# A change to a kernel

A Trainium2 kernel in raw Bass. Each change is traced through the code before it is run; then its result is given, and at the end why.

## The inputs

The reference program's inputs, by name, type and shape:

~~~text
x: float32 [32, 128, 512]
ctx_512: float32 [32, 128, 128]
g_xattn: float32 [1]
g_ffn: float32 [1]
L0_ffn_Wr: float32 [512, 7]
L0_ffn_br: float32 [7]
L0_ffn_gate_bias: float32 [7]
L0_ffn_Wup: float32 [7, 512, 512]
L0_ffn_bup: float32 [7, 512]
L0_ffn_Wgate: float32 [7, 512, 512]
L0_ffn_bgate: float32 [7, 512]
L0_ffn_Wdown: float32 [7, 512, 512]
L0_ffn_bdown: float32 [7, 512]
L0_ffn_Wsu: float32 [512, 512]
L0_ffn_bsu: float32 [512]
L0_ffn_Wsg: float32 [512, 512]
L0_ffn_bsg: float32 [512]
L0_ffn_Wsd: float32 [512, 512]
L0_ffn_bsd: float32 [512]
~~~

## The kernel

This version passes the check below. Parts that the changes do not touch are left out, as marked.

~~~python
import concourse.bass as bass
from concourse import mybir
from contextlib import ExitStack
import numpy as np
F32 = mybir.dt.float32
F16 = mybir.dt.float16
I32 = mybir.dt.int32
ALU = mybir.AluOpType
ACT = mybir.ActivationFunctionType
AX = mybir.AxisListType
P = 128
NB = 32
HID = 512
KT = HID // P
CTX = 128
NH = 32
NKV = 8
D = HID // NH
UNITS = 4
HPU = NH // UNITS
BLK = NH // 2
E_R = 7
E_ALL = 8
TT = 256
EPS = 1e-5
WS = 64.0
BIG = 3.0e38
SLOT_TILES = NB * P * 2 // TT + E_R - 1
SH_TILES = NB * P // TT
SH_A = SH_TILES // 2
N_TILES = SLOT_TILES + SH_TILES
SH_B0 = SH_A + SLOT_TILES
R_COLS = SLOT_TILES * TT // P
EARLY = NB * SH_A // SH_TILES
SB = 4
XC = 8
ROOTS = (0, 1)
def need(eng, sem, value):
    if isinstance(value, int) and value <= 0:
        return
    eng.wait_ge(sem, value)
def program(nc, a, out):
    ctx = ExitStack()
    phase = ExitStack()
    with ctx:
        def sb(name, shape, dt, where=ctx):
            return where.enter_context(nc.sbuf_tensor(name, shape, dt))
        def sem(name):
            return ctx.enter_context(nc.semaphore(name))
        wsc = nc.dram_tensor("wsc", (E_ALL * KT, 3, P, 2 * HID), F16, kind="Internal").ap()
        xnd = nc.dram_tensor("xnd", (NB * P, 2 * HID), F16, kind="Internal").ap()
        idd = nc.dram_tensor("idd", (R_COLS * P, 1), F32, kind="Internal").ap()
        ysl = nc.dram_tensor("ysl", (SH_B0 * TT, HID), F32, kind="Internal").ap()
        X = sb("X", [P, NB, HID], F32)
        id16 = sb("id16", [P, P], F16)
        id32 = sb("id32", [P, P], F32)
        tri = sb("tri", [P, P], F16)
        one16 = sb("one16", [P, P], F16)
        gts = sb("gts", [P, 2], F32)
        tg = sb("tg", [P, 2], F32)
        st1 = sb("st1", [P, NB, 6], F32)
        mv1 = sb("mv1", [P, NB, 2], F32)
        ln = sb("ln", [P, 6, NB], F32)
        ln2 = sb("ln2", [P, 6, NB], F32)
        st2 = sb("st2", [P, NB, 6], F32)
        mv2 = sb("mv2", [P, NB, 2], F32)
        eps = sb("eps", [P, 1], F32)
        wr32 = sb("wr32", [P, KT, E_R], F32)
        wrs = sb("wrs", [P, 2, KT, E_R], F16)
        brb = sb("brb", [P, E_R], F32)
        gbb = sb("gbb", [P, E_R], F32)
        idx = sb("idx", [P, R_COLS], I32)
        pos = sb("pos", [P, NB, 2], I32)
        prb = sb("prb", [P, 2, NB], F32)
        etab = sb("etab", [P, N_TILES], I32)
        chg = sb("chg", [P, N_TILES], I32)
        tok = sb("tok", [P, NB], F32)
        idr = sb("idr", [R_COLS, P], F32)
        rpos = sb("rpos", [P, NB, 2], I32)
        sct = sb("sct", [P, 2, SB, 2], I32)
        stk = sb("stk", [P, 2, SB], F32)
        def sa(name, shape, dt):
            return sb(name, shape, dt, phase)
        C = sa("C", [P, NB, NKV * D], F32)
        xn32 = sa("xn32", [P, 2, HID], F32)
        qcat = sa("qcat", [P, 2, NH, 4, D], F16)
        kcat = sa("kcat", [P, 4, NKV, 2, 4, D], F16)
        qT = sa("qT", [P, 2, BLK, P], F16)
        kT = sa("kT", [P, 2, NKV, P], F16)
        negm = sa("negm", [P, 2, 2, BLK // 2], F16)
        negT = sa("negT", [BLK, 2, P], F16)
        Pt = sa("Pt", [P, 2, HPU, P], F32)
        Ps = sa("Ps", [P, 2, 2, HPU, P], F16)
        rec = sa("rec", [P, 2, NH // 2], F32)
        att = sa("att", [P, 2, HID], F32)
        wst = sa("wst", [P, 2, 3, HID], F32)
        whl = sa("whl", [P, 2, 3, 2, HID], F16)
        x2n = sa("x2n", [P, 4, HID], F32)
        xhl = sa("xhl", [P, 4, 2, HID], F16)
        xhT = sa("xhT", [P, 2, 2 * KT, P], F16)
        gate = sa("gate", [P, NB, 8], F32)
        bia = sa("bia", [P, NB, 8], F32)
        oh = sa("oh", [P, 2, NB, 8], F32)
        r1 = sa("r1", [P, NB, 8], F32)
        r2 = sa("r2", [P, NB, 8], F32)
        r3 = sa("r3", [P, NB, 8], F32)
        msum = sa("msum", [P, NB, 8], F16)
        mx = sa("mx", [P, NB], F32)
        rev8 = sa("rev8", [P, 8], F32)
        sel = sa("sel", [P, 2, NB], F32)
        ex = sa("ex", [P, 2, NB], F32)
        e8 = sa("e8", [P, 6, 8], F32)
        i8 = sa("i8", [P, 2, 8], I32)
        it = sa("it", [P, SLOT_TILES], F32)
        ef = sa("ef", [P, 2, SLOT_TILES], F32)
        phase.close()
        wb = sb("wb", [P, 2, 3, KT, 2, HID], F16)
        bb = sb("bb", [P, 2, 2, KT], F32)
        bd = sb("bd", [P, 2, HID], F32)
        xs = sb("xs", [P, 2, 2, 2 * HID], F16)
        xT = sb("xT", [P, 2, 2, KT, TT], F16)
        u32 = sb("u32", [P, 2, KT, TT], F32)
        uhl = sb("uhl", [P, 2, KT, TT], F16)
        sl = sb("sl", [P, KT, TT], F32)
        g32 = sb("g32", [P, KT, TT], F32)
        ghl = sb("ghl", [P, 2, KT, TT], F16)
        ixr = sb("ixr", [P, 2, 2], I32)
        ixf = sb("ixf", [P, 4, 2], I32)
        yb = sb("yb", [P, 2, 2, HID], F32)
        yg = sb("yg", [P, 4, 2, HID], F32)
        ys = sb("ys", [P, 2, HID], F32)
        ob = sb("ob", [P, 4, HID], F32)
        PS = [ctx.enter_context(nc.psum_tensor(f"PS{i}", [P, 2, 512], F32)) for i in range(4)]
        S = {}
        for n in ("const_in wr_in id0 id_ready ones_ready vone tanh_done tg_free var1 std1 ln1_ready chain chainp "
                  "xn_ready kh_ready qh_ready k_split v_ready q_split tk_done tq0_done tq1_done kT_ready qT0_ready qT1_ready "
                  "plo_g plo_v m_done max_done negx_done negT_ready t_done exp_done pv_done att_ready x1_ready rec_done st2_ready "
                  "w64_ready whi_ready wlo_ready "
                  "var2 std2 ln2_ready x2n_ready x2h_ready x2l_ready t2_done x2T_ready gate_done wrs_ready wrh_ready "
                  "rt_mask rt_cnt rt_sel rt_exp rt_pos rt_etab idz id_scat id_load idT idx_ready phaseC "
                  "xt_done xTa_ready xTv_ready l1_done l2_done l3_done u_ready uh_ready ul_ready s_ready g_ready gh_ready gl_ready y_ready "
                  "ix_ready sct_ready cx").split():
            S[n] = sem(n)
        neg_in = [sem(f"neg_in{j}") for j in range(2)]
        x_in = [sem(f"x_in{c}") for c in range(XC)]
        c_in = [sem(f"c_in{c}") for c in range(2)]
        w_in = [sem(f"w_in{j}") for j in range(2)]
        w_out = [sem(f"w_out{j}") for j in range(2)]
        x2_out = [sem(f"x2_out{j}") for j in range(4)]
        wl_in = [[sem(f"wl_in{l}{j}") for j in range(2)] for l in range(3)]
        bi_in = [sem(f"bi_in{j}") for j in range(2)]
        xs_in = [sem(f"xs_in{j}") for j in range(2)]
        xg_in = [sem(f"xg_in{j}") for j in range(2)]
        y_out = [sem(f"y_out{j}") for j in range(2)]
        scat = [sem(f"scat{j}") for j in range(2)]
        yg_in = [sem(f"yg_in{j}") for j in range(4)]
        ys_in = [sem(f"ys_in{j}") for j in range(2)]
        cmb = [sem(f"cmb{j}") for j in range(4)]
        o_out = [sem(f"o_out{j}") for j in range(4)]
        block = ctx.enter_context(nc.Block())
        Mb, Tb = PS[0], PS[1]
        Rb = PS[2]
        Ob = PS[3]
        Rb16 = [Rb[:, j, :].bitcast(F16).rearrange("p (n c) -> p n c", c=P) for j in range(2)]
        Obv = [Ob[:, j, 0:(NH // 2) * (D + 1)].rearrange("p (h c) -> p h c", c=D + 1) for j in range(2)]
        NT = [Ob[0:BLK, j, 384:384 + P // 2].bitcast(F16) for j in range(2)]
        LG = PS[0][:, 0, 0:NB * 8].rearrange("p (b e) -> p b e", e=8)
        def over_batches(eng, body):
            body(0, 0, 0)
            body(0, 1, 1)
            with eng.Fori(0, (NB - 4) // 4) as i:
                for k in range(4):
                    body(2 * i + 1 + k // 2, k % 2, (k + 2) % 4)
            body(NB // 2 - 1, 0, NB % 4 + 2)
            body(NB // 2 - 1, 1, NB % 4 + 3)
        def follow(half, par, quad, n):
            b = par + n
            if isinstance(half, int) and 2 * half + b >= NB:
                return None
            return half + b // 2, b % 2, (quad + n) % 4
        def number(half, par):
            return 2 * half + par
        def loads(half):
            if isinstance(half, int):
                return min(max(1, half - SH_A // 2 + 2), SLOT_TILES // 2 + 2)
            return half - SH_A // 2 + 2
        def tokens(half, shared=None):
            if shared is None:
                shared = not SH_A // 2 <= half < SH_B0 // 2
            if not shared:
                return xg_in, 32 * (half - SH_A // 2 + 1)
            late = isinstance(half, int) and half < SH_A // 2 or shared == "early"
            return xs_in, 32 * (half + 1 if late else half - SLOT_TILES // 2 + 1)
        def over_tiles(tile):
            first, second = SH_A // 2, SH_B0 // 2
            peeled = [0], [first - 1], [second - 1, second], [N_TILES // 2 - 1]
            loops = [(lambda h: 1, lambda h: tokens(h, "early")), (loads, lambda h: tokens(h, False)),
                     (lambda h: loads(N_TILES), lambda h: tokens(h, "late"))]
            for n, halves in enumerate(peeled):
                for half in halves:
                    for par in range(2):
                        tile(half, par, loads, tokens)
                if n < 3:
                    yield halves[-1] + 1, peeled[n + 1][0], *loops[n]
        @block.sync
        def _(sp):
            def load_w(b, par):
                sp.dma_start(wst[:, par, :, :], a["wall"][b]).then_inc(w_in[par], 16)
            xv = a["x"].rearrange("b p d -> p b d")
            n = NB // XC
            for c in range(XC):
                sp.dma_start(X[:, c * n:(c + 1) * n, :], xv[:, c * n:(c + 1) * n, :]).then_inc(x_in[c], 16)
                if c < 2:
                    cs = slice(0, n) if c == 0 else slice(n, NB)
                    sp.dma_start(C[:, cs, :], a["ctx"].rearrange("b t d -> t b d")[:, cs, :]).then_inc(c_in[c], 16)
                if c == 0:
                    load_w(0, 0)
                    load_w(1, 1)
                    sp.dma_start(gts[:, 0:1], a["g_xattn"].unsqueeze(0).to_broadcast([P, 1])).then_inc(S["const_in"], 16)
                    sp.dma_start(gts[:, 1:2], a["g_ffn"].unsqueeze(0).to_broadcast([P, 1])).then_inc(S["const_in"], 16)
                    sp.dma_start(brb[:, :], a["br"].unsqueeze(0).to_broadcast([P, E_R])).then_inc(S["const_in"], 16)
                    sp.dma_start(gbb[:, :], a["gbias"].unsqueeze(0).to_broadcast([P, E_R])).then_inc(S["const_in"], 16)
                    sp.dma_start(wr32[:, :, :], a["wr"].rearrange("(k p) e -> p k e", p=P)).then_inc(S["wr_in"], 16)
            def neg_rows(half, par, pair):
                sp.wait_ge(S["negT_ready"], 2 * number(half, par) + pair + 1)
                sp.dma_start(qT[3 * D::64, par, BLK // 2 * pair:BLK // 2 * (pair + 1), :],
                             negT[:, pair, :]).then_inc(neg_in[pair], 16)
            def store_w(half, par, last):
                b = number(half, par)
                sp.wait_ge(S["wlo_ready"], b + 1)
                sp.dma_start(wsc[bass.ds(b, 1)].rearrange("o l p r -> (o p) l r"),
                             whl[:, par, :, :, :].rearrange("p l h c -> p l (h c)")).then_inc(w_out[par], 16)
                if not last:
                    load_w(b + 2, par)
            neg_rows(0, 0, 0)
            def body(half, par, quad):
                nx = follow(half, par, quad, 1)
                neg_rows(half, par, 1)
                if not (isinstance(half, int) and number(half, par) == 0):
                    pv = (half - 1, 1) if par == 0 else (half, 0)
                    store_w(*pv, nx is None)
                if nx is not None:
                    neg_rows(*nx[:2], 0)
# ... lines 244 to 254 left out
            def expert(i):
                return sp.value_load(etab[0:1, bass.ds(i, 1)], min_val=0, max_val=E_ALL - 1)
            def other(i):
                return {"cond": sp.value_load(chg[0:1, bass.ds(i, 1)], min_val=0, max_val=1)}
            def load_layer(l, e, par, cond):
                sp.dma_start(wb[:, par, l, :, :, :].rearrange("p k h c -> p k (h c)"),
                             wsc.rearrange("(e k) l p r -> e l p k r", k=KT)[bass.ds(e, 1), l].rearrange("o p k r -> (o p) k r"), **cond).then_inc(wl_in[l][par], 16)
            def load_bias(e, par, cond):
                sp.dma_start(bb[:, par, :, :].rearrange("p l k -> p (l k)"),
                             a["bcol"][bass.ds(e, 1)].rearrange("o p r -> (o p) r"), **cond).then_inc(bi_in[par], 16)
                sp.dma_start(bd[:, par, :], a["bdown"][bass.ds(e, 1), :].to_broadcast([P, HID]), **cond).then_inc(bi_in[par], 16)
            def store_y(i, par):
                sp.wait_ge(S["y_ready"], 2 * i + 2)
                sp.dma_start(ysl[bass.ds(i * TT, TT), :].rearrange("(t p) c -> p t c", p=P), yb[:, par, :, :]).then_inc(y_out[par], 16)
            def load_x(i, par, b):
                need(sp, S["xt_done"], 2 * i - 2)
                for t in range(2):
                    sp.dma_start(xs[:, par, t, :], xnd[bass.ds((b + t) * P, P), :]).then_inc(xs_in[par], 16)
# ... lines 273 to 300 left out
            def yes(i):
                return always
# ... lines 303 to 312 left out
            def early_rows(n):
                for k in range(2):
                    need(sp, cmb[k], n)
                    sp.dma_start(ys[:, k, :], ysl[bass.ds((2 * n + k) * P, P), :]).then_inc(ys_in[k], 16)
            def puts(n):
                for slot in range(4):
                    sp.wait_ge(cmb[slot], n + 1)
                    b = 2 * n + slot % 2 + (EARLY if slot >= 2 else 0)
                    sp.dma_start(out[bass.ds(b, 1)].rearrange("o p c -> (o p) c"), ob[:, slot, :]).then_inc(o_out[slot], 16)
# ... lines 322 to 324 left out
            def late(j, par, more):
                if more:
                    load_x(SH_B0 + j + 2, par, EARLY + 2 * j + 4)
                puts(j - 1)
                early_rows(j)
# ... lines 330 to 338 left out
        def _(g):
            cp = [0]
            def link(ins):
                cp[0] += 1
                ins.then_inc(S["chainp"], 1)
                g.wait_ge(S["chainp"], cp[0])
# ... lines 345 to 349 left out
            g.wait_ge(S["id_ready"], 2)
            g.tensor_copy(id16[:, :], id32[:, :]).then_inc(S["id_ready"], 1)
            g.affine_select(out=tri[:, :], in_=one16[:, :], compare_op=ALU.is_gt, fill=0.0, base=0,
                            pattern=[[1, P]], channel_multiplier=-1).then_inc(S["id_ready"], 1)
# ... lines 354 to 367 left out
            def split_kq(half, par, quad):
                b = 2 * half + par
                g.wait_ge(S["kh_ready"], b + 1)
                cv = C[:, bass.ds(b, 1), :].rearrange("p o (h d) -> p (o h) d", d=D)
                g.tensor_tensor(kcat[:, quad, :, :, 1, :], cv.unsqueeze(2).to_broadcast([P, NKV, 2, D]),
                                kcat[:, quad, :, :, 0, :], ALU.subtract).then_inc(S["k_split"], 1)
                g.wait_ge(S["qh_ready"], b + 1)
                g.wait_ge(S["xn_ready"], b + 1)
                g.tensor_tensor(qcat[:, par, :, 0, :], xn32[:, par, :].rearrange("p (h d) -> p h d", d=D),
                                qcat[:, par, :, 1, :], ALU.subtract).then_inc(S["q_split"], 1)
            def low_p(half, par, u):
                g.wait_ge(S["exp_done"], 2 * (UNITS * (2 * half + par) + u + 1))
                g.tensor_tensor(Ps[:, u % 2, 1, :, :], Pt[:, u % 2, :, :], Ps[:, u % 2, 0, :, :], ALU.subtract).then_inc(S["plo_g"], 1)
            def residual(half, par):
                b = 2 * half + par
                g.wait_ge(S["att_ready"], 2 * b + 2)
                xv = X[:, bass.ds(b, 1), :].rearrange("p o c -> p (o c)")
                g.tensor_tensor(xv, xv, att[:, par, :], ALU.add).then_inc(S["x1_ready"], 1)
            def weights_lo(half, par):
                b = 2 * half + par
                g.wait_ge(S["whi_ready"], b + 1)
                g.tensor_tensor(whl[:, par, :, 1, :], wst[:, par, :, :], whl[:, par, :, 0, :], ALU.subtract).then_inc(S["wlo_ready"], 1)
# ... lines 390 to 393 left out
            def body(half, par, quad):
                if not (isinstance(half, int) and number(half, par) == 0):
                    residual(*((half - 1, 1) if par == 0 else (half, 0)))
                low_p(half, par, 1)
                after = follow(half, par, quad, 2)
                if after is not None:
                    split_kq(*after)
                low_p(half, par, 3)
                weights_lo(half, par)
            over_batches(g, body)
            residual(NB // 2 - 1, 1)
            def low2(i):
                for k in range(4):
                    g.wait_ge(S["x2n_ready"], 4 * i + k + 1)
                    g.wait_ge(S["x2h_ready"], 4 * i + k + 1)
                    g.tensor_tensor(xhl[:, k, 1, :], x2n[:, k, :], xhl[:, k, 0, :], ALU.subtract).then_inc(S["x2l_ready"], 1)
# ... lines 410 to 437 left out
            def gather(i, par):
                g.wait_ge(S["xt_done"], 2 * i - 2)
                g.nop(nofuse=True)
                g.tensor_copy(ixr[:, par, :], idx[:, bass.ds(2 * (i - SH_A), 2)]).then_inc(S["ix_ready"], 1)
                g.wait_ge(S["ix_ready"], i - SH_A + 1)
                g.nop(nofuse=True)
                for t in range(2):
                    g.indirect_dma_start(out=xs[:, par, t, :], out_offset=None, in_=xnd,
                                         in_offset=bass.IndirectOffsetOnAxis(ap=ixr[:, par, t:t + 1], axis=0)).then_inc(xg_in[par], 16)
# ... lines 447 to 451 left out
            def fetch(n):
                for slot in range(4):
                    b = 2 * n + slot % 2 + (EARLY if slot >= 2 else 0)
                    if not isinstance(n, int):
                        g.wait_ge(cmb[slot], n)
                        g.nop(nofuse=True)
# ... lines 458 to 467 left out
        def _(act):
# ... lines 469 to 471 left out
            def root1(n, bs):
                act.wait_ge(S["var1"], n)
                act.activation(ln[:, 2, bs], mv1[:, bs, 1], ACT.Sqrt, bias=eps[:, 0:1]).then_inc(S["std1"], 1)
# ... lines 475 to 479 left out
            def high(half, par, quad):
                b = 2 * half + par
                need(act, S["pv_done"], UNITS * (b - 3))
                cv = C[:, bass.ds(b, 1), :].rearrange("p o (h d) -> p (o h) d", d=D)
                for dup in range(2):
                    ins = act.activation(kcat[:, quad, :, dup, 0:3:2, :], cv.unsqueeze(2).to_broadcast([P, NKV, 2, D]), ACT.Copy)
                ins.then_inc(S["kh_ready"], 1)
                need(act, S["tq1_done"], b - 1)
                act.activation(qcat[:, par, :, 1:3, :], X[:, bass.ds(b, 1), :].rearrange("p o (h d) -> p (o h) d", d=D).unsqueeze(2).to_broadcast([P, NH, 2, D]),
                               ACT.Identity, bias=ln[:, 1, bass.ds(b, 1)], scale=ln[:, 0, bass.ds(b, 1)]).then_inc(S["qh_ready"], 1)
            def evac_q0(half, par):
                b = 2 * half + par
                act.wait_ge(S["tq0_done"], b + 1)
                act.activation(qT[:, par, 0:8, :], Rb16[1], ACT.Copy).then_inc(S["qT0_ready"], 1)
            def exps(half, par, u):
                n = UNITS * (2 * half + par) + u
                need(act, S["pv_done"], n - 1)
                for odd in range(2):
                    act.wait_ge(S["t_done"], 2 * n + odd + 1)
                    heads = slice(odd * 4, odd * 4 + 4)
                    act.activation(Ps[:, u % 2, 0, heads, :].rearrange("p h s -> p (h s)"), Tb[:, odd, :], ACT.Exp, scale=float(D) ** -0.5)
                    act.activation(Pt[:, u % 2, heads, :].rearrange("p h s -> p (h s)"), Tb[:, odd, :], ACT.Exp, scale=float(D) ** -0.5).then_inc(S["exp_done"], 1)
            def weights_hi(half, par):
                b = 2 * half + par
                act.wait_ge(S["w64_ready"], b + 1)
                if not (isinstance(b, int) and b < 2):
                    act.wait_ge(w_out[par], 16 * half)
                act.activation(whl[:, par, :, 0, :], wst[:, par, :, :], ACT.Copy).then_inc(S["whi_ready"], 1)
# ... lines 508 to 510 left out
            def body(half, par, quad):
# ... lines 512 to 516 left out
                exps(half, par, 1)
                if isinstance(half, int) and (half, par) == ROOTS:
                    root1(2, slice(NB // XC, NB))
                    act.wait_ge(S["ln1_ready"], 2)
# ... lines 521 to 530 left out
            def norm2(i, first):
                for k in range(4):
                    b = 4 * i + k
                    if not first:
                        act.wait_ge(S["t2_done"], b - 3)
                        act.wait_ge(x2_out[k], 16 * i)
                    act.activation(xhl[:, k, 0, :], X[:, bass.ds(b, 1), :].rearrange("p o c -> p (o c)"),
                                   ACT.Identity, bias=ln2[:, 1, bass.ds(b, 1)], scale=ln2[:, 0, bass.ds(b, 1)]).then_inc(S["x2h_ready"], 1)
# ... lines 539 to 544 left out
            def evac_x(i, par):
                act.wait_ge(S["xt_done"], 2 * i + 1)
                need(act, S["l1_done"], 2 * i - 2)
                act.activation(xT[:, par, :, :, 0:P], PS[3][:, 0, :].bitcast(F16).rearrange("p (h k c) -> p h k c", h=2, k=KT),
                               ACT.Copy).then_inc(S["xTa_ready"], 1)
            def up_out(i, par, n_loads):
                for hf in range(2):
                    act.wait_ge(S["l1_done"], 2 * i + hf + 1)
                    if hf == 0:
                        act.wait_ge(bi_in[par], 32 * n_loads)
                        need(act, S["g_ready"], 2 * i - 2)
                    for m in range(2 * hf, 2 * hf + 2):
                        ins = act.activation(u32[:, par, m, :], PS[0][:, hf, bass.ds((m % 2) * TT, TT)], ACT.Identity,
                                             bias=bb[:, par, 0, m:m + 1], scale=1.0 / WS)
                    ins.then_inc(S["u_ready"], 2 // 2)
            def gate_out(i, par):
                for hf in range(2):
                    act.wait_ge(S["l2_done"], 2 * i + hf + 1)
                    need(act, S["g_ready"], 2 * i - 1 + hf)
                    for m in range(2 * hf, 2 * hf + 2):
                        ins = act.activation(sl[:, m, :], PS[1][:, hf, bass.ds((m % 2) * TT, TT)], ACT.Silu,
                                             bias=bb[:, par, 1, m:m + 1], scale=1.0 / WS)
                    ins.then_inc(S["s_ready"], 1)
            evac_x(0, 0)
            up_out(0, 0, 1)
            def tile(half, par, loads_of, tokens_of):
                i = 2 * half + par
                last = isinstance(i, int) and i == N_TILES - 1
                if not last:
                    evac_x(i + 1, 1 - par)
                gate_out(i, par)
                if not last:
                    up_out(i + 1, 1 - par, loads_of(half + par))
# ... lines 578 to 582 left out
        def _(v):
            cv = [0]
            def link(ins):
                cv[0] += 1
                ins.then_inc(S["chain"], 1)
                v.wait_ge(S["chain"], cv[0])
# ... lines 589 to 591 left out
            def stats1(c):
                v.wait_ge(x_in[c], 16)
                for b in range(c * n, (c + 1) * n):
                    ins = v.bn_stats(st1[:, b, :], X[:, b, :])
                link(ins)
                for b in range(c * n, (c + 1) * n):
                    ins = v.bn_aggr(mv1[:, b, :], st1[:, b, :])
                return ins
            def rstd(mv, t, bs):
                link(v.reciprocal(t[:, 3, bs], t[:, 2, bs]))
                link(v.tensor_scalar(t[:, 4, bs], mv[:, bs, 1], EPS, None, ALU.add))
                link(v.tensor_tensor(t[:, 4, bs], t[:, 4, bs], t[:, 3, bs], ALU.mult))
                link(v.tensor_tensor(t[:, 4, bs], t[:, 4, bs], t[:, 3, bs], ALU.mult))
                link(v.tensor_scalar(t[:, 4, bs], t[:, 4, bs], -0.5, 1.5, ALU.mult, ALU.add))
                link(v.tensor_tensor(t[:, 0, bs], t[:, 4, bs], t[:, 3, bs], ALU.mult))
                return v.scalar_tensor_tensor(out=t[:, 1, bs], in0=mv[:, bs, 0], scalar=-1.0, in1=t[:, 0, bs], op0=ALU.mult, op1=ALU.mult)
# ... lines 608 to 626 left out
            def norm1(half, par):
                b = 2 * half + par
                need(v, S["q_split"], b - 1)
                v.tensor_scalar(xn32[:, par, :], X[:, bass.ds(b, 1), :].rearrange("p o c -> p (o c)"), ln[:, 0, bass.ds(b, 1)],
                                ln[:, 1, bass.ds(b, 1)], ALU.mult, ALU.add).then_inc(S["xn_ready"], 1)
            def evac_k(half, par):
                b = 2 * half + par
                v.wait_ge(S["tk_done"], b + 1)
                v.tensor_copy(kT[:, par, :, :], Rb16[0]).then_inc(S["kT_ready"], 1)
            def evac_q1(half, par):
                b = 2 * half + par
                v.wait_ge(S["tq1_done"], b + 1)
                v.tensor_copy(qT[:, par, 8:16, :], Rb16[0]).then_inc(S["qT1_ready"], 1)
            def maxes(half, par, u):
                b = number(half, par)
                if u % 2 == 0:
                    need(v, S["negx_done"], 2 * b - 1 + u // 2)
                for odd in range(2):
                    v.wait_ge(S["m_done"], 2 * (UNITS * b + u) + odd + 1)
                    v.tensor_reduce(negm[:, u // 2, odd, u % 2 * 4:u % 2 * 4 + 4], Mb[:, odd, :].rearrange("p (j t) -> p j t", t=CTX),
                                    AX.X, ALU.max, negate=True).then_inc(S["max_done"], 1)
            def evac_neg(half, par, pair):
                b = number(half, par)
                v.wait_ge(S["negx_done"], 2 * b + pair + 1)
                need(v, neg_in[pair], 16 * b)
                v.tensor_copy(negT[:, pair, :], NT[pair]).then_inc(S["negT_ready"], 1)
            def low_p(half, par, u):
                v.wait_ge(S["exp_done"], 2 * (UNITS * (2 * half + par) + u + 1))
                v.tensor_tensor(Ps[:, u % 2, 1, :, :], Pt[:, u % 2, :, :], Ps[:, u % 2, 0, :, :], ALU.subtract).then_inc(S["plo_v"], 1)
            def normalise(half, par, hf):
                b = 2 * half + par
                v.wait_ge(S["pv_done"], UNITS * b + 2 * hf + 2)
                v.reciprocal(rec[:, hf, :], Obv[hf][:, :, D]).then_inc(S["rec_done"], 1)
                v.wait_ge(S["rec_done"], 4 * b + 2 * hf + 1)
                v.tensor_scalar(rec[:, hf, :], rec[:, hf, :], tg[:, 0:1], None, ALU.mult).then_inc(S["rec_done"], 1)
                v.wait_ge(S["rec_done"], 4 * b + 2 * hf + 2)
                need(v, S["x1_ready"], b - 1)
                v.tensor_tensor(att[:, par, hf * 256:(hf + 1) * 256].rearrange("p (h d) -> p h d", d=D), Obv[hf][:, :, 0:D],
                                rec[:, hf, :].unsqueeze(2).to_broadcast([P, NH // 2, D]), ALU.mult).then_inc(S["att_ready"], 1)
            def stats2(half, par):
                b = 2 * half + par
                v.wait_ge(S["x1_ready"], b + 1)
                v.bn_stats(st2[:, bass.ds(b, 1), :].rearrange("p o c -> p (o c)"),
                           X[:, bass.ds(b, 1), :].rearrange("p o c -> p (o c)")).then_inc(S["st2_ready"], 1)
            def weights64(half, par):
                b = 2 * half + par
                v.wait_ge(w_in[par], 16 * (half + 1))
                v.tensor_scalar(wst[:, par, :, :], wst[:, par, :, :], WS, None, ALU.mult).then_inc(S["w64_ready"], 1)
# ... lines 675 to 682 left out
            def body(half, par, quad):
                nx = follow(half, par, quad, 1)
                after = follow(half, par, quad, 2)
                pv = (half - 1, 1) if par == 0 else (half, 0)
                start = isinstance(half, int) and number(half, par) == 0
                if nx is not None:
                    evac_k(*nx[:2])
                maxes(half, par, 3)
                if isinstance(half, int) and number(half, par) < 2:
                    late_stats1(number(half, par))
                if after is not None:
                    norm1(*after[:2])
# ... lines 695 to 721 left out
            rstd(mv2, ln2, slice(0, NB)).then_inc(S["ln2_ready"], 1)
            v.wait_ge(S["ln2_ready"], 1)
            def norm2(b, k):
                need(v, S["x2l_ready"], b - 3)
                v.tensor_scalar(x2n[:, k, :], X[:, bass.ds(b, 1), :].rearrange("p o c -> p (o c)"), ln2[:, 0, bass.ds(b, 1)],
                                ln2[:, 1, bass.ds(b, 1)], ALU.mult, ALU.add).then_inc(S["x2n_ready"], 1)
            def evac_x2(b, k):
                v.wait_ge(S["t2_done"], b + 1)
                need(v, S["gate_done"], b - 1)
                v.tensor_copy(xhT[:, k % 2, :, :], Rb16[k % 2]).then_inc(S["x2T_ready"], 1)
            for b in range(3):
                norm2(b, b)
            def four(i, last):
                for k in range(4):
                    if not (last and k > 0):
                        norm2(4 * i + k + 3, (k + 3) % 4)
                    evac_x2(4 * i + k, k)
            four(0, False)
            with v.Fori(1, NB // 4 - 1) as i:
                four(i, False)
            four(NB // 4 - 1, True)
            def over_b(ap):
                return ap.unsqueeze(1).to_broadcast([P, NB, ap.shape[-1]])
            def over_e(ap):
                return ap.unsqueeze(2).to_broadcast([P, NB, 8])
            v.wait_ge(S["gate_done"], NB)
            link(v.memset(gate[:, :, :], 0.0))
            link(v.memset(bia[:, :, :], -BIG))
            link(v.scalar_tensor_tensor(out=gate[:, :, 0:E_R], in0=LG[:, :, 0:E_R], scalar=1.0 / WS, in1=over_b(brb[:, :]),
                                        op0=ALU.mult, op1=ALU.add))
            link(v.tensor_tensor(bia[:, :, 0:E_R], gate[:, :, 0:E_R], over_b(gbb[:, :]), ALU.add))
            v.wait_ge(S["id_ready"], 7)
            for k in range(2):
                link(v.tensor_reduce(mx[:, :], bia[:, :, :], AX.X, ALU.max))
                link(v.tensor_tensor(r1[:, :, :], bia[:, :, :], over_e(mx[:, :]), ALU.is_equal))
                link(v.tensor_tensor(r1[:, :, :], r1[:, :, :], over_b(rev8[:, :]), ALU.mult))
                link(v.tensor_reduce(mx[:, :], r1[:, :, :], AX.X, ALU.max))
                link(v.tensor_tensor(oh[:, k, :, :], over_b(rev8[:, :]), over_e(mx[:, :]), ALU.is_equal))
                if k == 0:
                    link(v.scalar_tensor_tensor(out=bia[:, :, :], in0=oh[:, 0, :, :], scalar=-BIG, in1=bia[:, :, :], op0=ALU.mult, op1=ALU.add))
                link(v.tensor_tensor(r2[:, :, :], oh[:, k, :, :], gate[:, :, :], ALU.mult))
                link(v.tensor_reduce(sel[:, k, :], r2[:, :, :], AX.X, ALU.add))
            v.tensor_tensor(msum[:, :, :], oh[:, 0, :, :], oh[:, 1, :, :], ALU.add).then_inc(S["rt_mask"], 1)
            link(v.tensor_tensor(mx[:, :], sel[:, 0, :], sel[:, 1, :], ALU.max))
            v.tensor_tensor(sel[:, :, :], sel[:, :, :], mx[:, :].unsqueeze(1).to_broadcast([P, 2, NB]), ALU.subtract).then_inc(S["rt_sel"], 1)
            v.wait_ge(S["rt_exp"], 1)
            link(v.tensor_tensor(mx[:, :], ex[:, 0, :], ex[:, 1, :], ALU.add))
            link(v.reciprocal(mx[:, :], mx[:, :]))
            link(v.tensor_scalar(mx[:, :], mx[:, :], tg[:, 1:2], None, ALU.mult))
            link(v.tensor_tensor(prb[:, :, :], ex[:, :, :], mx[:, :].unsqueeze(1).to_broadcast([P, 2, NB]), ALU.mult))
            v.wait_ge(S["rt_cnt"], 2)
            CNT = PS[1][:, 1, 0:NB * 8].rearrange("p (b e) -> p b e", e=8)
            RNK = PS[1][:, 0, 0:NB * 8].rearrange("p (b e) -> p b e", e=8)
            link(v.tensor_copy(r1[:, :, :], CNT))
            src, dst, s = r1, r2, 1
            while s < NB:
                link(v.tensor_copy(dst[:, 0:s, :], src[:, 0:s, :]))
                link(v.tensor_tensor(dst[:, s:NB, :], src[:, s:NB, :], src[:, 0:NB - s, :], ALU.add))
                src, dst, s = dst, (r3 if dst is r2 else r2), 2 * s
            link(v.tensor_scalar(e8[:, 0, :], src[:, NB - 1, :], float(TT - 1), None, ALU.add))
            link(v.tensor_copy(i8[:, 0, :], e8[:, 0, :]))
            link(v.tensor_scalar(i8[:, 1, :], i8[:, 0, :], TT.bit_length() - 1, None, ALU.logical_shift_right))
            link(v.tensor_copy(e8[:, 1, :], i8[:, 1, :]))
            ends, nxt, s = 1, 2, 1
            while s < 8:
                link(v.tensor_copy(e8[:, nxt, 0:s], e8[:, ends, 0:s]))
                link(v.tensor_tensor(e8[:, nxt, s:8], e8[:, ends, s:8], e8[:, ends, 0:8 - s], ALU.add))
                ends, nxt, s = nxt, nxt + 1, 2 * s
            link(v.tensor_tensor(e8[:, 5, :], e8[:, ends, :], e8[:, 1, :], ALU.subtract))
            link(v.tensor_scalar(e8[:, 5, :], e8[:, 5, :], float(TT), None, ALU.mult))
            tot = dst
            link(v.tensor_tensor(tot[:, :, :], src[:, :, :], r1[:, :, :], ALU.subtract))
            link(v.tensor_tensor(tot[:, :, :], tot[:, :, :], over_b(e8[:, 5, :]), ALU.add))
            link(v.tensor_tensor(tot[:, :, :], tot[:, :, :], RNK, ALU.add))
            for k in range(2):
                link(v.tensor_tensor(r1[:, :, :], tot[:, :, :], oh[:, k, :, :], ALU.mult))
                link(v.tensor_reduce(sel[:, k, :], r1[:, :, :], AX.X, ALU.add))
            v.tensor_copy(rpos[:, :, :].rearrange("p b k -> p k b"), sel[:, :, :]).then_inc(S["rt_pos"], 1)
            link(v.tensor_scalar(sel[:, :, :], sel[:, :, :], float(SH_A * TT), None, ALU.add))
            link(v.tensor_copy(pos[:, :, :].rearrange("p b k -> p k b"), sel[:, :, :]))
            link(v.memset(ef[:, 0, :], 0.0))
            for e in range(E_R):
                link(v.scalar_tensor_tensor(out=ef[:, (e + 1) % 2, :], in0=it[:, :], scalar=e8[:, ends, e:e + 1],
                                            in1=ef[:, e % 2, :], op0=ALU.is_ge, op1=ALU.add))
            link(v.tensor_scalar(ef[:, 0, :], ef[:, E_R % 2, :], float(E_R - 1), None, ALU.min))
            link(v.tensor_copy(etab[:, SH_A:SH_B0], ef[:, 0, :]))
            v.wait_ge(S["idx_ready"], 2)
            link(v.tensor_tensor(chg[:, 2:N_TILES], etab[:, 2:N_TILES], etab[:, 0:N_TILES - 2], ALU.not_equal))
            v.memset(mx[:, :], 0.0).then_inc(S["phaseC"], 1)
            def evac_x(i, par):
                v.wait_ge(S["xt_done"], 2 * i + 2)
                need(v, S["l1_done"], 2 * i - 2)
                v.tensor_copy(xT[:, par, :, :, P:TT], PS[3][:, 1, :].bitcast(F16).rearrange("p (h k c) -> p h k c", h=2, k=KT)).then_inc(S["xTv_ready"], 1)
            def split_u(i, par):
                for hf in range(2):
                    ms = slice(2 * hf, 2 * hf + 2)
                    v.wait_ge(S["u_ready"], 2 * i + hf + 1)
                    need(v, S["l2_done"], 2 * i)
                    v.tensor_copy(uhl[:, 0, ms, :], u32[:, par, ms, :]).then_inc(S["uh_ready"], 1)
                    v.wait_ge(S["uh_ready"], 2 * i + hf + 1)
                    v.tensor_tensor(uhl[:, 1, ms, :], u32[:, par, ms, :], uhl[:, 0, ms, :], ALU.subtract).then_inc(S["ul_ready"], 1)
            def gating(i, par):
                for hf in range(2):
                    ms = slice(2 * hf, 2 * hf + 2)
                    v.wait_ge(S["s_ready"], 2 * i + hf + 1)
                    v.tensor_tensor(g32[:, ms, :], sl[:, ms, :], u32[:, par, ms, :], ALU.mult).then_inc(S["g_ready"], 1)
                    v.wait_ge(S["g_ready"], 2 * i + hf + 1)
                    need(v, S["l3_done"], 2 * i)
                    v.tensor_copy(ghl[:, 0, ms, :], g32[:, ms, :]).then_inc(S["gh_ready"], 1)
                    v.wait_ge(S["gh_ready"], 2 * i + hf + 1)
                    v.tensor_tensor(ghl[:, 1, ms, :], g32[:, ms, :], ghl[:, 0, ms, :], ALU.subtract).then_inc(S["gl_ready"], 1)
            def down_out(i, par, stored):
                for t in range(2):
                    v.wait_ge(S["l3_done"], 2 * i + t + 1)
                    if t == 0:
                        need(v, y_out[par], 16 * stored)
                    v.scalar_tensor_tensor(out=yb[:, par, t, :], in0=PS[2][:, t, :], scalar=1.0 / WS, in1=bd[:, par, :],
                                           op0=ALU.mult, op1=ALU.add).then_inc(S["y_ready"], 1)
            def step_of(n, k):
                for slot in range(4):
                    b = 2 * n + slot % 2 + (EARLY if slot >= 2 else 0)
                    xv = X[:, bass.ds(b, 1), :].rearrange("p o c -> p (o c)")
                    if k < 2:
                        if k == 0:
                            v.wait_ge(yg_in[slot], 32 * n + 32)
                        else:
                            v.wait_ge(S["cx"], 8 * n + slot + 1)
                        v.scalar_tensor_tensor(out=xv, in0=yg[:, slot, k, :], scalar=prb[:, k, bass.ds(b, 1)], in1=xv,
                                               op0=ALU.mult, op1=ALU.add).then_inc(S["cx"], 1)
                        continue
                    v.wait_ge(S["cx"], 8 * n + 4 + slot + 1)
                    if slot < 2:
                        v.wait_ge(ys_in[slot], 16 * n + 16)
                    else:
                        v.wait_ge(S["y_ready"], 2 * (SH_B0 + n) + 2)
                    need(v, o_out[slot], 16 * n)
                    shared = ys[:, slot, :] if slot < 2 else yb[:, yb_par[0], slot - 2, :]
                    v.scalar_tensor_tensor(out=ob[:, slot, :], in0=shared, scalar=tg[:, 1:2], in1=xv,
                                           op0=ALU.mult, op1=ALU.add).then_inc(cmb[slot], 1)
            yb_par = [0]
            evac_x(0, 0)
            split_u(0, 0)
            def tile(half, par, stored, beside=None):
                i = 2 * half + par
                last = isinstance(i, int) and i == N_TILES - 1
                if not last:
                    evac_x(i + 1, 1 - par)
                gating(i, par)
                if beside is not None:
                    step_of(beside, 0)
                if not last:
                    split_u(i + 1, 1 - par)
                if beside is not None:
                    yb_par[0] = 1 - par
                    step_of(beside, 1)
                    step_of(beside, 2)
                down_out(i, par, stored)
            for par in range(2):
                tile(0, par, 0)
            with v.Fori(1, SH_A // 2 - 1) as h:
                for par in range(2):
                    tile(h, par, h)
            v.wait_ge(S["idT"], 1)
            v.tensor_copy(idx[:, :], PS[2][:, 0, 0:R_COLS]).then_inc(S["idx_ready"], 1)
            with v.Fori(SH_A // 2 - 1, SH_B0 // 2) as h:
                for par in range(2):
                    tile(h, par, h)
            tile(SH_B0 // 2, 0, SH_B0 // 2)
            tile(SH_B0 // 2, 1, SH_B0 // 2, 0)
            with v.Fori(SH_B0 // 2 + 1, N_TILES // 2 - 1) as h:
                for par in range(2):
                    tile(h, par, SH_B0 // 2, 2 * h + par - SH_B0 - 1)
            for par in range(2):
                tile(N_TILES // 2 - 1, par, SH_B0 // 2, N_TILES - 2 + par - SH_B0 - 1)
            yb_par[0] = (N_TILES - 1) % 2
            for k in range(3):
                step_of(SH_TILES - SH_A - 1, k)
        @block.tensor
        def _(pe):
            pe.wait_ge(S["id_ready"], 4)
            pe.wait_ge(S["vone"], 10)
            def tr_k(half, par, quad):
                b = 2 * half + par
                pe.wait_ge(S["k_split"], b + 1)
                need(pe, S["qT1_ready"], b)
                for kv in range(NKV):
                    ins = pe.transpose(Rb16[0][:, kv, :], kcat[:, quad, kv, :, :, :].rearrange("p o r d -> p (o r d)"), id16[:, :])
                ins.then_inc(S["tk_done"], 1)
            def tr_q(half, par, part):
                b = 2 * half + par
                if part == 0:
                    pe.wait_ge(S["q_split"], b + 1)
                    need(pe, S["qT0_ready"], b)
                else:
                    pe.wait_ge(S["kT_ready"], b + 1)
                for j in range(BLK // 2):
                    blk = part * BLK // 2 + j
                    ins = pe.transpose(Rb16[1 - part][:, j, :], qcat[:, par, 2 * blk:2 * blk + 2, :, :].rearrange("p h r d -> p (h r d)"), id16[:, :])
                ins.then_inc(S["tq1_done"] if part else S["tq0_done"], 1)
            def scores_max(half, par, u, odd):
                b = 2 * half + par
                if u == 0:
                    pe.wait_ge(S["kT_ready"], b + 1)
                    pe.wait_ge(S["qT0_ready"], b + 1)
                if u == 2:
                    pe.wait_ge(S["qT1_ready"], b + 1)
                need(pe, S["max_done"], 2 * (UNITS * b + u) + odd - 1)
                rows = slice(64 * odd, 64 * odd + 3 * D)
                for j in range(HPU // 2):
                    ins = pe.matmul(Mb[:, odd, j * P:(j + 1) * P], qT[rows, par, 4 * u + j, :], kT[rows, par, 2 * u + j // 2, :],
                                    start=True, stop=True)
                ins.then_inc(S["m_done"], 1)
            def scores_T(half, par, u, odd):
                b = number(half, par)
                pe.wait_ge(neg_in[u // 2], 16 * (b + 1))
                need(pe, S["exp_done"], 2 * (UNITS * b + u) + odd - 1)
                rows = slice(64 * odd, 64 * odd + 3 * D + 1)
                for kv in range(2):
                    ins = pe.matmul(Tb[:, odd, kv * 256:(kv + 1) * 256], kT[rows, par, 2 * u + kv, :],
                                    qT[rows, par, 4 * u + 2 * kv:4 * u + 2 * kv + 2, :].rearrange("p n c -> p (n c)"),
                                    start=True, stop=True)
                ins.then_inc(S["t_done"], 1)
            def step(half, par, u, nxt):
                for odd in range(2):
                    if nxt is not None:
                        scores_max(*nxt, odd)
                    scores_T(half, par, u, odd)
            def outputs(half, par, quad, u):
                b = 2 * half + par
                pe.wait_ge(S["plo_g"] if u % 2 else S["plo_v"], 2 * b + u // 2 + 1)
                if u % 2 == 0:
                    need(pe, S["att_ready"], 2 * (b - 1) + u // 2 + 1)
                for j in range(HPU // 2):
                    for odd in range(2):
                        c = (u % 2) * HPU + 2 * j + odd
                        head = odd * 4 + j
                        kv = kcat[:, quad, 2 * u + j // 2, 0, :, :].rearrange("p r d -> p (r d)")
                        o = Ob[:, u // 2, c * (D + 1):(c + 1) * (D + 1)]
                        pe.matmul(o, Ps[:, u % 2, 0, head, :], kv[:, 2 * D:3 * D + 1], start=True, stop=False)
                        pe.matmul(o[:, 0:D], Ps[:, u % 2, 0, head, :], kv[:, D:2 * D], start=False, stop=False)
                        ins = pe.matmul(o, Ps[:, u % 2, 1, head, :], kv[:, 2 * D:3 * D + 1], start=False, stop=True)
                ins.then_inc(S["pv_done"], 1)
            def tr_neg(half, par, pair):
                b = number(half, par)
                pe.wait_ge(S["max_done"], 2 * (UNITS * b + 2 * pair + 2))
                need(pe, S["negT_ready"], 2 * b - 1 + pair)
                pe.transpose(NT[pair], negm[:, pair, :, :].rearrange("p o j -> p (o j)"), id16[:, :]).then_inc(S["negx_done"], 1)
            tr_k(0, 0, 0)
            tr_q(0, 0, 0)
            tr_q(0, 0, 1)
            for u in range(3):
                for odd in range(2):
                    scores_max(0, 0, u, odd)
                if u == 1:
                    tr_neg(0, 0, 0)
            def body(half, par, quad):
                nx = follow(half, par, quad, 1)
                if nx is not None:
                    tr_k(*nx)
                    tr_q(*nx[:2], 0)
                step(half, par, 0, (half, par, 3))
                if not (isinstance(half, int) and number(half, par) == 0):
                    outputs(*((half - 1, 1) if par == 0 else (half, 0)), (quad - 1) % 4, 3)
                tr_neg(half, par, 1)
                step(half, par, 1, nx and (*nx[:2], 0))
                outputs(half, par, quad, 0)
                if nx is not None:
                    tr_q(*nx[:2], 1)
                step(half, par, 2, nx and (*nx[:2], 1))
                outputs(half, par, quad, 1)
                if nx is not None:
                    tr_neg(*nx[:2], 0)
                step(half, par, 3, nx and (*nx[:2], 2))
                outputs(half, par, quad, 2)
            over_batches(pe, body)
            outputs(NB // 2 - 1, 1, NB % 4 + 3, 3)
            def tr_x2(b, k):
                pe.wait_ge(S["x2l_ready"], b + 1)
                need(pe, S["x2T_ready"], b - 1)
                for n in range(2 * KT):
                    ins = pe.transpose(Rb16[k % 2][:, n, :], xhl[:, k, n // KT, (n % KT) * P:(n % KT + 1) * P], id16[:, :])
                ins.then_inc(S["t2_done"], 1)
            def gates(b, k):
                pe.wait_ge(S["x2T_ready"], b + 1)
                terms = [(xh, wh, kt) for xh, wh in ((0, 0), (0, 1), (1, 0)) for kt in range(KT)]
                for n, (xh, wh, kt) in enumerate(terms):
                    ins = pe.matmul(PS[0][:, 0, bass.ds(b * 8, E_R)], xhT[:, k % 2, xh * KT + kt, :], wrs[:, wh, kt, :],
                                    start=(n == 0), stop=(n == len(terms) - 1))
                ins.then_inc(S["gate_done"], 1)
            pe.wait_ge(S["qT1_ready"], NB)
            pe.wait_ge(S["qT0_ready"], NB)
            pe.wait_ge(S["wrs_ready"], 2)
            pe.wait_ge(S["max_done"], 2 * UNITS * NB)
            tr_x2(0, 0)
            def four(i, last):
                for k in range(4):
                    if not (last and k == 3):
                        tr_x2(4 * i + k + 1, (k + 1) % 4)
                    gates(4 * i + k, k)
            four(0, False)
            with pe.Fori(1, NB // 4 - 1) as i:
                four(i, False)
            four(NB // 4 - 1, True)
            pe.wait_ge(S["rt_mask"], 1)
            pe.wait_ge(S["exp_done"], 2 * UNITS * NB)
            mv = msum[:, :, :].rearrange("p b e -> p (b e)")
            pe.matmul(PS[1][:, 0, 0:NB * 8], tri[:, :], mv, start=True, stop=True).then_inc(S["rt_cnt"], 1)
            pe.matmul(PS[1][:, 1, 0:NB * 8], one16[:, :], mv, start=True, stop=True).then_inc(S["rt_cnt"], 1)
            pe.wait_ge(S["phaseC"], 1)
            def tr_x(i, par, come):
                pe.wait_ge(come[0][par], come[1])
                for t in range(2):
                    need(pe, S["xTv_ready"] if t else S["xTa_ready"], i)
                    src = PS[3][:, t, :].bitcast(F16).rearrange("p (n c) -> p n c", c=P)
                    for n in range(2 * KT):
                        ins = pe.transpose(src[:, n, :], xs[:, par, t, n * P:(n + 1) * P], id16[:, :])
                    ins.then_inc(S["xt_done"], 1)
            TERMS = [(w, x, k) for w, x in ((0, 0), (0, 1), (1, 0)) for k in range(KT)]
            def feature_layer(l, bank, rhs, i, par, n_loads, free, done):
                pe.wait_ge(wl_in[l][par], 16 * n_loads)
                for hf in range(2):
                    need(pe, free, 2 * i - 1 + hf)
                    for m in range(2 * hf, 2 * hf + 2):
                        for n, (w, x, k) in enumerate(TERMS):
                            ins = pe.matmul(bank[:, hf, (m % 2) * TT:(m % 2 + 1) * TT], wb[:, par, l, k, w, m * P:(m + 1) * P],
                                            rhs(x, k), start=(n == 0), stop=(n == len(TERMS) - 1))
                    ins.then_inc(done, 1)
            def up(i, par, n_loads):
                pe.wait_ge(S["xTa_ready"], i + 1)
                pe.wait_ge(S["xTv_ready"], i + 1)
                feature_layer(0, PS[0], lambda x, k: xT[:, par, x, k, :], i, par, n_loads, S["u_ready"], S["l1_done"])
            def gate_l(i, par, n_loads):
                pe.wait_ge(S["ul_ready"], 2 * i + 2)
                feature_layer(1, PS[1], lambda x, k: uhl[:, x, k, :], i, par, n_loads, S["s_ready"], S["l2_done"])
            def down(i, par, n_loads):
                pe.wait_ge(wl_in[2][par], 16 * n_loads)
                pe.wait_ge(S["gl_ready"], 2 * i + 2)
                for t in range(2):
                    need(pe, S["y_ready"], 2 * i - 1 + t)
                    for n, (w, x, k) in enumerate(TERMS):
                        ins = pe.matmul(PS[2][:, t, :], ghl[:, x, k, t * P:(t + 1) * P], wb[:, par, 2, k, w, :],
                                        start=(n == 0), stop=(n == len(TERMS) - 1))
                    ins.then_inc(S["l3_done"], 1)
            tr_x(0, 0, tokens(0))
            up(0, 0, 1)
            def tile(half, par, loads_of, tokens_of):
                i = 2 * half + par
                last = isinstance(i, int) and i == N_TILES - 1
                if isinstance(i, int) and i == SH_A - 2:
                    pe.wait_ge(S["id_load"], 16)
                    pe.wait_ge(S["y_ready"], 2 * i)
                    pe.transpose(PS[2][:, 0, 0:R_COLS], idr[:, :], id32[0:R_COLS, 0:R_COLS]).then_inc(S["idT"], 1)
                if not last:
                    tr_x(i + 1, 1 - par, tokens_of(half + par))
                gate_l(i, par, loads_of(half))
                if not last:
                    up(i + 1, 1 - par, loads_of(half + par))
                if isinstance(i, int) and i == SH_A - 2:
                    pe.wait_ge(S["idx_ready"], 3)
                down(i, par, loads_of(half))
            for lo, hi, *of in over_tiles(tile):
                with pe.Fori(lo, hi) as h:
                    tile(h, 0, *of)
                    tile(h, 1, *of)
def kernel(x, ctx_512, g_xattn, g_ffn, L0_ffn_Wr, L0_ffn_br, L0_ffn_gate_bias, L0_ffn_Wup, L0_ffn_bup, L0_ffn_Wgate,
           L0_ffn_bgate, L0_ffn_Wdown, L0_ffn_bdown, L0_ffn_Wsu, L0_ffn_bsu, L0_ffn_Wsg, L0_ffn_bsg, L0_ffn_Wsd, L0_ffn_bsd):
    import concourse.bacc as _bacc
    from concourse import mybir as _mybir
    from concourse.bass_utils import run_bass_kernel_spmd as _run
    def joined(routed, shared):
        return np.concatenate([np.asarray(routed), np.asarray(shared)[None]], axis=0)
    layers = [joined(L0_ffn_Wup, L0_ffn_Wsu), joined(L0_ffn_Wgate, L0_ffn_Wsg), joined(L0_ffn_Wdown, L0_ffn_Wsd)]
    wall = np.stack([w.reshape(E_ALL * KT, P, HID) for w in layers], axis=2)
    cols = np.stack([joined(L0_ffn_bup, L0_ffn_bsu), joined(L0_ffn_bgate, L0_ffn_bsg)], axis=1)
    bcol = cols.reshape(E_ALL, 2 * KT, P).transpose(0, 2, 1)
    given = {
        "x": x, "ctx": ctx_512, "g_xattn": g_xattn, "g_ffn": g_ffn, "wr": L0_ffn_Wr, "br": L0_ffn_br, "gbias": L0_ffn_gate_bias,
        "wall": wall, "bcol": bcol, "bdown": joined(L0_ffn_bdown, L0_ffn_bsd),
    }
    nc = _bacc.Bacc("TRN2", target_bir_lowering=False, num_devices=1)
    arrays, args = {}, {}
    for name, value in given.items():
        v = np.ascontiguousarray(value)
        arrays[f"in_{name}"] = v
        args[name] = nc.dram_tensor(f"in_{name}", v.shape, _mybir.dt.from_np(v.dtype), kind="ExternalInput").ap()
    out = nc.dram_tensor("out_0", (NB, P, HID), _mybir.dt.float32, kind="ExternalOutput").ap()
    program(nc, args, out)
    r = _run(nc, [arrays], core_ids=[0])
    return r.results[0]["out_0"]
~~~

## The check

Each version is built for the chip and then run in the instruction-level simulator with its race detector on. The run must end, and the outputs must be finite and agree with the reference within bounds. A version can fail by a data race, a semaphore race, a deadlock, NaN or inf, wrong values, a read of memory that it has not written, or a refusal by the build. The simulator fills memory that was never written with NaN and refuses most reads of bytes that still belong to an earlier tile.

## Change 1, to the kernel above

~~~diff
--- before.py
+++ after.py
@@ -34,6 +34,8 @@
 EARLY = NB * SH_A // SH_TILES
 SB = 4
 XC = 8
+WARM = 40
+WARM_AT = 1
 ROOTS = (0, 1)
 def need(eng, sem, value):
     if isinstance(value, int) and value <= 0:
@@ -904,6 +906,9 @@
                 b = 2 * half + par
                 pe.wait_ge(S["k_split"], b + 1)
                 need(pe, S["qT1_ready"], b)
+                if isinstance(half, int) and b == WARM_AT:
+                    for _ in range(WARM):
+                        pe.transpose(Rb16[0][:, 0, :], id16[:, :], id16[:, :])
                 for kv in range(NKV):
                     ins = pe.transpose(Rb16[0][:, kv, :], kcat[:, quad, kv, :, :, :].rearrange("p o r d -> p (o r d)"), id16[:, :])
                 ins.then_inc(S["tk_done"], 1)
~~~

### Trace

1. The diff, hunk by hunk.
- Hunk 1 adds the constants `WARM = 40` and `WARM_AT = 1`; no buffer or semaphore.
- Hunk 2 adds to `tr_k`, for a Python-integer `half` with `b == 1`, forty `pe.transpose(Rb16[0][:, 0, :], id16[:, :], id16[:, :])`. They read `id16` in SBUF and write `PS[2][:, 0, :]`. They carry no increment or wait, and stand after the waits on `k_split` and `qT1_ready`.

2. When the block is emitted. The prologue `tr_k(0, 0, 0)` has b = 0: skipped. `body(0, 0, 0)` computes `follow(0, 0, 0, 1)` = (0, 1, 1), so `tr_k(0, 1, 1)` has b = 1 and emits the forty. `body(0, 1, 1)` gives (1, 0, 2), b = 2: skipped. Inside `Fori`, `half` is `2 * i + 1 + k // 2`, not an int, so `isinstance` fails and `b == WARM_AT` is never evaluated. At the end `body(15, 0, 2)` gives b = 31, skipped, and `body(15, 1, 3)` has `nx` None. The block appears once. The loop name `_` is local to `tr_k` and shadows nothing that is used there.

3. Are the operands legal? `Rb16[0]` is 512 fp32 columns viewed as 1024 F16, split with c = 128 into [128, 8, 128]. Slot 0 is [128, 128] F16, bytes 0 to 255 of the bank on each partition. Input and identity are both `id16`, [128, 128] F16 in SBUF. The Trainium skill, "PSUM — Partial Sum Buffer", states that a transpose writes its input dtype uncast, and that a 2-byte transpose lands correctly when runs have unit step, even length and a 4-byte-aligned start. Here: F16 into F16, step 1, length 128, offset 0. One tensor in both roles is only read twice. No allocation is added.

4. Is `id16` written first? `g.tensor_copy(id16[:, :], id32[:, :]).then_inc(S["id_ready"], 1)` follows `g.wait_ge(S["id_ready"], 2)`, and the `affine_select` into `tri` increments next, which accounts for 3 and 4. TensorE opens with `pe.wait_ge(S["id_ready"], 4)`. Further increments exist, since VectorE waits for 7, in lines left out; they are not traced. The printed wait precedes every TensorE read of `id16`, the new ones included, and the whole tile is written by that copy.

5. Could the forty writes hit the bank while another engine reads it? History of `Rb16[0]` before this point:
- `tr_k(0)` writes it, `tk_done` = 1; `evac_k` waits `tk_done >= 1`, copies to `kT`, `kT_ready` = 1.
- `tr_q(0, 0, 1)` waits `kT_ready >= 1`, writes `Rb16[1 - part]` = `Rb16[0]`, `tq1_done` = 1.
- `evac_q1` waits `tq1_done >= 1`, runs `v.tensor_copy(qT[:, par, 8:16, :], Rb16[0]).then_inc(S["qT1_ready"], 1)`.

For b = 1, `need(pe, S["qT1_ready"], b)` emits a wait for 1. Only `evac_q1` of batch 0 can supply it, because that of batch 1 needs `tq1_done >= 2`, issued later on TensorE. The increment sits on the copy itself, so the read is complete. The new block follows that wait. ScalarE's `evac_q0` reads `Rb16[1]`, the other 2 KiB bank of `PS[2]`, so no collision arises there.

6. Neighbours on TensorE: could an identity block survive in slot 0? The forty writes are followed by kv = 0..7, and kv = 0 writes the same 256 bytes with no semaphore between. The same PSUM page states that matmuls start and complete in program order, so PSUM writes land in issue order; a transpose is a matmul in transpose mode. Its warning concerns different row tiles; both the new and the real transposes take 128-partition operands from partition 0, the full array. The page adds that a 2-byte transpose never accumulates. The kv = 0 transpose therefore overwrites the identity. The next reader, `evac_k` for b = 1, waits `tk_done >= 2`, incremented on the kv = 7 transpose, after all of them.

7. Written-bits. The new transposes clear bits only in this bank, where the eight real transposes overwrite next. Open accumulation groups lie in `Ob` = `PS[3]`; `Mb` and `Tb` use `start=True, stop=True`. Later use of the bank in `down` begins with `start=(n == 0)`.

8. Counts and deadlock. `ins` is still the kv = 7 transpose, so `tk_done` runs 1, 2, ..., 32 as before. No wait is added or removed; the block only delays TensorE once. The call order of `evac_q1` lies in the left-out part of VectorE's `body` and is unchanged.

9. Weighing. No fault was found. The riskiest new access is the write into `Rb16[0][:, 0, :]` against `evac_q1`'s read of batch 0, closed by `need(pe, S["qT1_ready"], b)`. A small doubt remains over how the detector and builder treat repeated same-engine writes and a tensor in both operand roles. The version is expected to pass.

Verdict before the run: it passes the check (chance of passing: 93 in 100).

### Result

The version passed the check.

## Why change 1 passed

A near version failed with a data race:

~~~text
PsumBankConflict: PSUM bank conflict (core 0): PE WRITE(PS3) and the earlier DVE READ(PS3) both use PSUM bank 6, partitions 0-31, and nothing orders them: the earlier instruction is DVE instruction #68 and engine PE is only synchronized with DVE instructions through #64.
Prior Instruction I-3057 : DVE TensorTensor wait:S[rec_done]>=2 out=[dt.float32@att_set:[[1024, 128], [1, 256]]] in=[dt.float32@PS3_set:[[1024, 128], [17, 16], [1, 16]], dt.float32@rec_set:[[32, 128], [1, 16], [0, 16]]] op=AluOpType.mult  update:S[att_ready]++1
[cut]
~~~

From that version to this one:

~~~diff
--- before.py
+++ after.py
@@ -36,4 +36,5 @@
 XC = 8
 WARM = 40
+WARM_AT = 1
 ROOTS = (0, 1)
 def need(eng, sem, value):
@@ -906,4 +907,7 @@
                 pe.wait_ge(S["k_split"], b + 1)
                 need(pe, S["qT1_ready"], b)
+                if isinstance(half, int) and b == WARM_AT:
+                    for _ in range(WARM):
+                        pe.transpose(Rb16[0][:, 0, :], id16[:, :], id16[:, :])
                 for kv in range(NKV):
                     ins = pe.transpose(Rb16[0][:, kv, :], kcat[:, quad, kv, :, :, :].rearrange("p o r d -> p (o r d)"), id16[:, :])
@@ -981,6 +985,4 @@
                     tr_k(*nx)
                     tr_q(*nx[:2], 0)
-                if isinstance(half, int) and number(half, par) == 1:
-                    warm_up()
                 step(half, par, 0, (half, par, 3))
                 if not (isinstance(half, int) and number(half, par) == 0):
@@ -997,8 +999,4 @@
                 step(half, par, 3, nx and (*nx[:2], 2))
                 outputs(half, par, quad, 2)
-            def warm_up():
-                for _ in range(WARM):
-                    pe.transpose(WT, id16[:, :], id16[:, :])
-            WT = Ob[:, 0, 448:448 + P // 2].bitcast(F16)
             over_batches(pe, body)
             outputs(NB // 2 - 1, 1, NB % 4 + 3, 3)
~~~

The risk was PSUM bank sharing. The Trainium skill, "PSUM — Partial Sum Buffer", states that two engines on one bank × quadrant collide even at disjoint columns. The near version's message applies that rule.

Here the forty transposes write `Rb16[0][:, 0, :]` after `need(pe, S["qT1_ready"], b)`, a wait for 1 at b = 1. That count comes from `evac_q1`'s copy out of `Rb16[0]` for batch 0. The earlier reader, `evac_k`, is covered by `tr_q`'s wait on `kT_ready`. The kv = 0 transpose then overwrites slot 0 before `tk_done` reaches 2.

The near version wrote `WT = Ob[:, 0, 448:448 + P // 2]`, columns 448 to 511 of `PS3`'s first bank. I-3057 is the multiply in `normalise` for b = 0, hf = 0: it waits `rec_done >= 2` and reads `Obv[0]`, within columns 0 to 271 of that bank. TensorE waits for its `att_ready` increment only in `outputs`, where `2 * (b - 1) + u // 2 + 1` is 1 at b = 1, u = 0. That wait protects the passing kernel's `outputs` matmuls into the bank, but `warm_up()` stood before it. The printed message does not name the PE write; it is likely a `WT` transpose.

Behaviour on the chip and any speed gain: not run.

The trace in hindsight. The forecast was right. Step 5 decided it: the block sits behind the `qT1_ready` wait that already frees the bank. Step 6 closed the overwrite of slot 0.



Step 4's "accounts for 3 and 4" was a guess: the increments before `g.wait_ge(S["id_ready"], 2)` are in left-out lines. Step 8 left the call order of `evac_q1` to unprinted lines and said so.

The pass settles step 9's doubts for the builder and the simulator: they accept repeated TensorE writes to the same 256 bytes per partition, and `id16` in both operand roles. It settles nothing about the chip.

To carry over. When dummy TensorE instructions are added with a PSUM output, list the other engines' reads and writes of that whole bank, not only of those columns, and check that each earlier one is ordered before the new writes, for example by a wait, and each later one behind them. Also check that the real data overwrites the dummy output before the next reader's semaphore fires.
